# Two transformer layers with rotary causal attention and feed-forward blocks

A Trainium2 kernel in raw Bass, and a series of changes to it. Each change is traced through the code, then its result is given.

The kernel runs two layers over 2048 tokens of width 128, with 16 heads of 8 channels. In each attention layer the queries and keys are projected, rotated on `vector`, split into bf16 pieces on `scalar` and transposed by `stack` on `tensor`, in eight units of two token tiles, and `store` copies them out. The heads then run as four groups of 40 steps. In a step PE forms scores, ACT exponentiates them and PE accumulates the products, while the row maxima of later steps or of the next group are formed `LEAD` steps ahead. Counted semaphores order the engines, `sync` moves stacked rows by DMA, and banks 4, 5 and 7 rotate among scores, turned maxima and turned outputs under `bank_free`.

## The inputs

The reference program's inputs, by name, type and shape:

~~~text
L0_attn_x: float32 [1, 2048, 128]
L0_attn_w_qkv: float32 [128, 384]
L0_attn_w_o: float32 [128, 128]
L0_attn_log_scale: float32 [16]
L0_ffn_w1: float32 [512, 128]
L0_ffn_b1: float32 [512]
L0_ffn_w2: float32 [128, 512]
L0_ffn_b2: float32 [128]
L1_attn_W_q: float32 [128, 128]
L1_attn_W_k: float32 [128, 128]
L1_attn_W_v: float32 [128, 128]
L1_attn_W_o: float32 [128, 128]
L1_ffn_w_gate: int32 [384, 128]
L1_ffn_w_up: int32 [384, 128]
L1_ffn_w_down: int32 [128, 384]
~~~

## The kernel

This version passes the check below. Parts that the changes do not touch are left out, as marked.

~~~python
from contextlib import ExitStack
import numpy as np
import concourse.bass as bass
from concourse import mybir
FP32, BF16, I32 = mybir.dt.float32, mybir.dt.bfloat16, mybir.dt.int32
ALU = mybir.AluOpType
ACT = mybir.ActivationFunctionType
AX = mybir.AxisListType
P = 128
T, D = 2048, 128
H, DH = 16, 8
NT = T // P
BLK = 512
TPB = BLK // P
NB = T // BLK
TPU = 2
NU = NT // TPU
HG = 4
NG = H // HG
ROWS = 64
MROW = 48
VW = 32
HID0, HID1 = 512, 384
C0, C1 = HID0 // P, HID1 // P
EPS = 1e-5
SCALE = float(DH) ** -0.5
NEG = -1e30
FIRST = [sum(TPB * (q + 1) for q in range(b)) for b in range(NB + 1)]
STEPS = FIRST[NB]
LEAD = 20
LAG = 2
NSLOT = 16
S_BANKS, E_BANKS, O_BANK, X_BANK = 0, 4, 6, 7
AT_BANKS, WO_BANKS = (0, 1, 2, 4), (3, 3, 3, 5)
TURNING = (4, 5, 7)
def block_of(step):
    return max(b for b in range(NB) if FIRST[b] <= step)
# ... lines 38 to 46 left out
    def __init__(self, eng, sem):
        self.eng, self.sem, self.n = eng, sem, 0
# ... lines 49 to 56 left out
def build(nc, x_in, w_qkv, w_o0, log_scale, w1, b1, w2, b2, w_q, w_k, w_v, w_o1, w_gate, w_up, w_down, out):
    ctx = ExitStack()
    with ctx:
        def sb(name, shape, dt):
            return ctx.enter_context(nc.sbuf_tensor(name, shape, dt))
        def sem(name):
            return ctx.enter_context(nc.semaphore(name))
        X = sb("x_res", [P, NT, D], FP32)
        XN = sb("x_norm", [P, NT, D], FP32)
        ATT = XN
        VX = sb("v_all", [P, NT, H, DH + 1], FP32)
        QKA = sb("q_and_k_all", [P, 2, H // 2, T], BF16)
        QA, KA = QKA[:, 0], QKA[:, 1]
# ... lines 70 to 72 left out
        VG = sb("v_group", [P, NT, HG, VW], FP32)
        WORK = sb("work", [P, 11264], FP32)
        SIN = sb("sin", [P, 2, NT, H * DH // 2], FP32)
        COS = sb("cos", [P, 2, NT, H * DH // 2], FP32)
        WQKV = sb("w_qkv_sb", [P, 2, 3 * D], FP32)
        WO = sb("w_o_sb", [P, 2, D], FP32)
        W1T = sb("w1_t", [P, HID0], FP32)
        W2T = sb("w2_t", [P, C0, D], FP32)
        WGT = sb("w_gate_t", [P, HID1], FP32)
        WUT = sb("w_up_t", [P, HID1], FP32)
        WDT = sb("w_down_t", [P, C1, D], FP32)
        B1 = sb("b1_sb", [P, C0], FP32)
        B2 = sb("b2_sb", [P, D], FP32)
        IDF = sb("ident_f", [P, P], FP32)
        IDB = sb("ident_b", [P, P], BF16)
        CM = sb("causal_b", [P, P], BF16)
        STAT = sb("ln_stat", [P, NT, 6], FP32)
        MV = sb("ln_mv", [P, NT, 2], FP32)
        VAR = sb("ln_var", [P, NT], FP32)
        ROOT = sb("ln_root", [P, NT], FP32)
        RSTD = sb("ln_rstd", [P, NT], FP32)
        MX = sb("max_parts", [P, NB, TPB, HG], FP32)
        NM = sb("neg_max", [P, TPB * HG], FP32)
        NR = sb("neg_max_rest", [P, 2, TPB * HG], FP32)
        MP = sb("neg_max_bf", [P, TPB, HG, 3], BF16)
        MT = sb("neg_max_rows", [HG * 3, 2, BLK], BF16)
        RD = sb("o_recip", [P, TPB, HG], FP32)
        PS = ctx.enter_context(nc.psum_tensor("ps", [P, 8, 512], FP32))
        def bank(n):
            return PS[:, n, :]
        def bank_bf(n):
            return PS[:, n, :].bitcast(BF16)
        def work(at, n):
            return WORK[:, at:at + n]
        PR = WORK[:, 0:NSLOT * BLK].rearrange("p (s n) -> p s n", s=NSLOT)
        OT = work(NSLOT * BLK, BLK)
# ... lines 109 to 121 left out
        POSI = sb("positions_i", [P, NT], I32)
        POSF = sb("positions_f", [P, NT], FP32)
        TH0 = sb("angles_unscaled", [P, NT, DH // 2], FP32)
        ESC = sb("exp_log_scale", [P, H], FP32)
        AL = sb("mean_abs", [P, 2, C0], FP32)
        SG1, SG2 = SIN[:, 1].rearrange("p i m -> p (i m)")[:, 0:512], COS[:, 1].rearrange("p i m -> p (i m)")[:, 0:512]
        WI = [w.rearrange("p (c n) -> p c n", c=C1) for w in (WGT[:, :], WUT[:, :])] + [WDT[:, :, :]]
        TURNED = [[WQKV[:, 1, n * P:(n + 1) * P] for n in range(3)] + [WO[:, 1, :]],
                  [W1T[:, n * P:(n + 1) * P] for n in range(C0)], [W2T[:, n, :] for n in range(C0)],
                  *[[w[:, n, :] for n in range(C1)] for w in WI]]
        def load_inputs(sp):
            for b in range(NB):
                sp.dma_start(X[:, TPB * b:TPB * (b + 1), :],
                             x_in[0, BLK * b:BLK * (b + 1), :].rearrange("(i p) d -> p i d", p=P)).then_inc(ld_x[b], 16)
                if b == 0:
                    sp.dma_start(WQKV[:, 0, :], w_qkv).then_inc(ld_qkv, 16)
            sp.dma_start(W1T[:, :].rearrange("p (c d) -> p c d", c=C0),
                         w1.rearrange("(c p) d -> p c d", p=P)).then_inc(ld_w, 16)
            sp.dma_start(W2T[:, :, :], w2.rearrange("p (c n) -> p c n", c=C0)).then_inc(ld_w, 16)
            for n, w in enumerate((w_gate, w_up)):
                sp.dma_start(WI[n].bitcast(I32), w.rearrange("(c p) d -> p c d", p=P)).then_inc(ld_w, 16)
            sp.dma_start(WI[2].bitcast(I32), w_down.rearrange("p (c n) -> p c n", c=C1)).then_inc(ld_w, 16)
            for n, w in enumerate((w_q, w_k, w_v, w_o1)):
                sp.dma_start(TURNED[0][n], w).then_inc(ld_w, 16)
            sp.dma_start(WO[:, 0, :], w_o0).then_inc(ld_w, 16)
        def load_biases(act):
            act.dma_start(ESC[:, :], log_scale.rearrange("(a n) -> a n", a=1).broadcast_to([P, H])).then_inc(ld_b, 16)
            act.wait_ge(ld_b, 16)
            act.activation(ESC[:, :], ESC[:, :], ACT.Exp).then_inc(scale_ready, 1)
            act.dma_start(B1[:, :], b1.rearrange("(c p) -> p c", p=P), allow_slow_non_contiguous=True).then_inc(ld_b, 16)
            act.dma_start(B2[:, :], b2.rearrange("(a n) -> a n", a=1).broadcast_to([P, D])).then_inc(ld_b, 16)
# ... lines 153 to 162 left out
        def angles(eng, link, layer):
            th, k = (v[:, layer].rearrange("p i m -> p (i m)") for v in (SIN, COS))
            if layer == 0:
                link(eng.tensor_copy(POSF[:, :], POSI[:, :]))
            for f in range(DH // 2):
                ins = eng.tensor_scalar(TH0[:, :, f], POSF[:, :], (inv0, inv1)[layer][f], None, ALU.mult)
                last = link.mark(ins)
            eng.wait_ge(link.sem, last)
            th4 = th.rearrange("p (i h f) -> p i h f", i=NT, h=H)
            t0 = TH0[:, :, :].unsqueeze(2).broadcast_to([P, NT, H, DH // 2])
            if layer == 0:
                eng.wait_ge(scale_ready, 1)
                e = ESC[:, :].unsqueeze(1).unsqueeze(3).broadcast_to([P, NT, H, DH // 2])
                link(eng.tensor_tensor(th4, t0, e, ALU.mult))
            else:
                link(eng.tensor_copy(th4, t0))
            magic = 1.5 * 2.0 ** 23
            link(eng.tensor_scalar(k, th, float(1 / (2 * np.pi)), magic, ALU.mult, ALU.add))
            eng.tensor_scalar(k, k, magic, None, ALU.subtract).then_inc(turns_ready, 1)
        def reduce_angles(dve, link, layer):
            th, k = (v[:, layer].rearrange("p i m -> p (i m)") for v in (SIN, COS))
            dve.wait_ge(turns_ready, layer + 1)
            c1 = 6.28125
            c2 = float(np.float32(np.round((2 * np.pi - c1) * 2 ** 21) / 2 ** 21))
            c3 = float(np.float32(2 * np.pi - c1 - c2))
            for c in (c1, c2, c3):
                link(dve.scalar_tensor_tensor(out=th, in0=k, scalar=-c, in1=th, op0=ALU.mult, op1=ALU.add))
            dve.tensor_scalar(th, th, 3.1415925, -3.1415925, ALU.min, ALU.max).then_inc(theta_ready, 1)
        def sines(act, layer):
            th, k = (v[:, layer].rearrange("p i m -> p (i m)") for v in (SIN, COS))
            act.wait_ge(theta_ready, layer + 1)
            act.activation(k, th, ACT.Sin, scale=0.5).then_inc(sin_ready, 1)
            act.activation(th, th, ACT.Sin).then_inc(sin_ready, 1)
# ... lines 196 to 228 left out
        def keep_weights(dve, n):
            dve.wait_ge(w_turned, n + 1)
            if n == 0:
                dve.tensor_copy(WQKV[:, 1, :], PS[:, 0, 0:3 * D])
                dve.tensor_copy(WO[:, 1, :], PS[:, 0, 3 * D:4 * D]).then_inc(w_kept, 1)
            else:
                dst = (W1T[:, :], W2T[:, :, :].rearrange("p c n -> p (c n)"), WGT[:, :], WUT[:, :],
                       WDT[:, :, :].rearrange("p c n -> p (c n)"))[n - 1]
                dve.tensor_copy(dst, PS[:, n % 4, 0:dst.shape[1]]).then_inc(w_kept, 1)
        def row_statistics(dve, link, blocks, var_ready, loaded=None):
            ts = slice(TPB * blocks[0], TPB * (blocks[-1] + 1))
            for b in blocks:
                if loaded:
                    dve.wait_ge(loaded[b], 16)
                for i in range(TPB * b, TPB * (b + 1)):
                    n = link.mark(dve.bn_stats(STAT[:, i, :], X[:, i, :]))
            dve.wait_ge(link.sem, n)
            for i in range(ts.start, ts.stop):
                m = link.mark(dve.bn_aggr(MV[:, i, :], STAT[:, i, :]))
            dve.wait_ge(link.sem, m)
            dve.tensor_scalar(VAR[:, ts], MV[:, ts, 1], EPS, None, ALU.add).then_inc(var_ready, 1)
        def root(act, n, blocks, var_ready, root_ready):
            ts = slice(TPB * blocks[0], TPB * (blocks[-1] + 1))
            act.wait_ge(var_ready, n)
            act.activation(ROOT[:, ts], VAR[:, ts], ACT.Sqrt).then_inc(root_ready, 1)
        def invert_roots(dve, link, n, blocks, root_ready):
            ts = slice(TPB * blocks[0], TPB * (blocks[-1] + 1))
            dve.wait_ge(root_ready, n)
            link(dve.reciprocal(RSTD[:, ts], ROOT[:, ts]))
            link(dve.tensor_tensor(ROOT[:, ts], RSTD[:, ts], RSTD[:, ts], ALU.mult))
            link(dve.tensor_tensor(ROOT[:, ts], ROOT[:, ts], VAR[:, ts], ALU.mult))
            link(dve.tensor_scalar(ROOT[:, ts], ROOT[:, ts], -0.5, 1.5, ALU.mult, ALU.add))
            link(dve.tensor_tensor(RSTD[:, ts], RSTD[:, ts], ROOT[:, ts], ALU.mult))
        def normalise_rows(dve, b):
            for i in range(TPB * b, TPB * (b + 1)):
                last = dve.tensor_scalar(XN[:, i, :], X[:, i, :], MV[:, i, 0:1], RSTD[:, i:i + 1],
                                         ALU.subtract, ALU.mult)
            return last
        def attention(layer):
            L = f"l{layer}_"
# ... lines 269 to 276 left out
            pv_done, o_kept, o_turned = sem(L + "pv_done"), sem(L + "o_kept"), sem(L + "o_turned")
            recip, o_ready, normed = sem(L + "recip"), normalised[layer], att_normed[layer]
            turned, kept = sem(L + "xn_turned"), sem(L + "xn_kept")
            qkv_ready, qk_kept, v_kept = sem(L + "qkv_ready"), sem(L + "qk_kept"), sem(L + "v_kept")
            chain, rotated, rest1, rest2 = sem(L + "op_chain"), sem(L + "rotated"), sem(L + "rest1"), sem(L + "rest2")
            high, mid, low, doubled = sem(L + "high"), sem(L + "mid"), sem(L + "low"), sem(L + "doubled")
            edge, stacked, stored = sem(L + "edge"), sem(L + "stacked"), sem(L + "stacks_stored")
            QK = work(0, NU * 512).rearrange("p (u t a n) -> p u t a n", u=NU, t=TPU, a=2)
            ROT = [work(4096 + 512 * n, 512) for n in range(2)]
            tmp = [work(5120 + 256 * n, 256).rearrange("p (a t m) -> p t a m", t=TPU, a=2) for n in range(4)]
            R1, R2 = work(6144, 512), work(6656, 512)
            ASM = [work(7168 + 2048 * n, 2048).bitcast(BF16).rearrange("p (a t h c) -> p a t h c", t=TPU, a=2, h=H)
                   for n in range(2)]
            XNV = VG[:, :, :, :].rearrange("p i j c -> p (i j c)")
            def rows_of(v):
                return v.rearrange("p (r d) -> p r d", d=DH)
            def asm_rows(u, n):
                return ASM[u % 2].rearrange("p a t h c -> p (a t h) c")[:, :, DH * n:DH * (n + 1)]
            def part(u, a, n):
                return ASM[u % 2][:, a].rearrange("p t h c -> p (t h) c")[:, :, DH * n:DH * (n + 1)]
            def words(u, a):
                return ASM[u % 2][:, a].rearrange("p t h c -> p (t h) c").bitcast(I32)\
                    .rearrange("p r (n w) -> p r n w", w=DH // 2)
            BESIDE = {2: range(0, 2), 3: range(2, 4), 4: range(4, 5), 5: range(5, 6), 6: range(6, 9), 7: range(9, 12)}
            BEHIND = range(12, LEAD)
            M_END = {FIRST[b + 1] - 1: b for b in range(NB)}
            PREPARE = 22
            TURN_WEIGHTS = {23: (0,), 28: (1, 2, 3), 29: (4, 5)}
            TURN_ATT, PROJECT_ATT = {31: 0, 33: 1, 35: 2}, {32: 0, 34: 1, 36: 2}
            M_TURN, O_TURN, O_KEEP = 1, 4, 2
            def max_step(t):
                b = block_of(t)
                c, q = divmod(t - FIRST[b], TPB)
                return b, c, q, (BLK if c < b else P * (q + 1))
            def exp_step(s):
                b = block_of(s)
                kt = s - FIRST[b]
                return b, kt, P * max(0, kt - TPB * b)
            def beside(g, s, nxt):
                return (g, s + LEAD) if s < LEAD else (nxt, s - LEAD) if nxt is not None else None
            def maxima_ended(g, s, nxt, ago):
                t = s + LEAD - ago
                who, t = (g, t) if t < STEPS else (nxt, t - STEPS)
                return (who, M_END[t]) if t in M_END and who is not None else None
            def block_ended(g, s, prev, ago):
                t = s - ago
                who, t = (g, t) if t >= 0 else (prev, t + STEPS)
                return (who, M_END[t]) if t in M_END and who is not None else None
            def drive(eng, step):
                for s in range(LEAD):
                    step(0, s, None, None)
                with eng.Fori(0, NG - 1) as g:
                    for s in range(LEAD, STEPS):
                        step(g, s, None, g + 1)
                    for s in range(LEAD):
                        step(g + 1, s, g, None)
                for s in range(LEAD, STEPS):
                    step(NG - 1, s, None, None)
            def wait_for(eng, sem, value):
                if not (isinstance(value, int) and value <= 0):
                    if eng.engine in (mybir.EngineType.Pool, mybir.EngineType.SP):
                        wait(eng, sem, value)
                    else:
                        eng.wait_ge(sem, value)
            USES = []
# ... lines 342 to 351 left out
            def out_bank(b):
                return turning_bank(FIRST[b + 1] - 1 + O_TURN, "out", b)
            def bank_free(g, s, kind, n, prev):
                at = USES.index((s, kind, n)) - len(TURNING)
                while True:
                    if at < 0 and prev is None:
                        return e_done, 0
                    s, kind, n = USES[at % len(USES)]
                    before = 0 if at >= 0 else -1
                    if kind == "exp":
                        return e_done, g * (4 * STEPS) + (before * 4 * STEPS + 4 * s + n + 1)
                    if kind == "max":
                        ahead = 1 if s >= LEAD + M_TURN else 0
                        if not (isinstance(g, int) and g + before + ahead == NG):
                            return m_kept, g * NB + ((before + ahead) * NB + n + 1)
                    if kind == "out":
                        behind = 1 if s < O_TURN else 0
                        if not (isinstance(g, int) and g + before - behind < 0):
                            return o_ready, g * NB + ((before - behind) * NB + n + 1)
                    at -= len(TURNING)
            def sync(sp):
                if layer == 0:
                    load_inputs(sp)
                def load_max(g, b):
                    cols = slice(BLK * b, BLK * (b + 1))
                    for j in range(HG):
                        rows = slice(ROWS * (j % 2), ROWS * (j % 2) + 32)
# ... lines 379 to 393 left out
                for b in range(NB):
                    sp.wait_ge(stored, 8 * (b + 1))
                    load_max(0, b)
                    if b == NB - 1:
# ... lines 398 to 401 left out
                with sp.Fori(0, NG - 1) as g:
                    write_max(g, 2)
                    for b in range(NB):
                        wait_for(sp, s_full, g * (2 * STEPS) + 2 * (FIRST[NB - 1] + TPB * (b + 1)))
                        load_max(g + 1, b)
                    write_max(g, 3)
                    for b in range(NB):
                        wait_for(sp, e_full, g * (4 * STEPS) + 4 * (FIRST[NB - 1] + TPB * (b + 1)))
                        load_exp(g + 1, b)
                        if b < 2:
# ... lines 412 to 414 left out
                for b in range(NB):
                    sp.wait_ge(p1_loaded[b], 64 * NG)
                    sp.wait_ge(p2_loaded[b], 48 * NG)
                    sp.wait_ge(m_written[b], 64 * NG)
            def tensor(pe):
                def maxima(g, t, pairs=(0, 1)):
                    b, c, q, w = max_step(t)
                    if t == FIRST[b] and 0 in pairs:
                        wait_for(pe, p1_loaded[b], g * 64 + 64)
                    at = P * (TPB * b + q)
                    for pair in pairs:
                        wait_for(pe, s_read, g * (2 * STEPS) + (2 * t + pair - 1))
                        for j in (2 * pair, 2 * pair + 1):
                            rows = slice(32 * j, 32 * j + 32)
                            last = pe.matmul(PS[:, S_BANKS + j, 0:w], QK1[rows, 0, at:at + P],
                                             QK1[rows, 1, BLK * c:BLK * c + w], start=True, stop=(c < b))
                        if c == b:
                            for j in (2 * pair, 2 * pair + 1):
                                last = pe.matmul(PS[:, S_BANKS + j, w - P:w], IDB[:, :], CM[:, :],
                                                 start=False, stop=True)
                        last.then_inc(s_full, 1)
                def turn_max(g, b, at=None):
                    wait_for(pe, mp_ready, g * NB + (b + 1))
                    if at is None:
                        wait_for(pe, m_kept, b)
                    else:
                        wait_for(pe, *bank_free(*at))
                    for q in range(TPB):
                        last = pe.transpose(bank_bf(max_bank(g, b))[0:3 * HG, q * P:(q + 1) * P],
                                            MP[:, q, :, :].rearrange("p j n -> p (j n)"), IDB[:, :])
                    last.then_inc(m_turned, 1)
                def scores(g, s, j, prev):
# ... lines 447 to 451 left out
                    pe.matmul(PS[:, turning_bank(s, "exp", j), 0:BLK - q0], K2[:, j, kt * P:(kt + 1) * P],
                              Q2[:, j // 2, BLK * b + q0:BLK * (b + 1)], start=True, stop=True).then_inc(e_full, 1)
                def product(g, s):
                    b, kt, q0 = exp_step(s)
                    if kt == 0:
                        wait_for(pe, o_kept, g * NB + b)
                        wait_for(pe, v_loaded, g * NB + (b + 1))
                    wait_for(pe, e_done, g * (4 * STEPS) + 4 * (s + 1))
                    if kt >= TPB * b:
                        wait_for(pe, masked, g * NT + (kt + 1))
# ... lines 462 to 465 left out
                    last.then_inc(pv_done, 1)
                def turn_output(g, b, at=None):
                    wait_for(pe, o_kept, g * NB + (b + 1))
                    if at is not None:
                        wait_for(pe, *bank_free(*at))
                    for q in range(TPB):
                        last = pe.transpose(PS[:, out_bank(b), q * P:(q + 1) * P], OT[:, q * P:(q + 1) * P], IDF[:, :])
                    last.then_inc(o_turned, 1)
                def lead(g, t):
                    maxima(g, t)
                    if t - M_TURN in M_END:
                        turn_max(g, M_END[t - M_TURN])
                def step(g, s, prev, nxt):
                    at = beside(g, s, nxt)
                    scores(g, s, 0, prev)
                    if at:
                        maxima(*at, (0,))
                    scores(g, s, 1, prev)
                    if s >= LAG:
                        product(g, s - LAG)
                    elif prev is not None:
                        product(prev, STEPS + s - LAG)
                    scores(g, s, 2, prev)
                    if at:
                        maxima(*at, (1,))
                    scores(g, s, 3, prev)
                    if who := maxima_ended(g, s, nxt, M_TURN):
                        turn_max(*who, (g, s, "max", who[1], prev))
                    if who := block_ended(g, s, prev, O_TURN):
                        turn_output(*who, (g, s, "out", who[1], prev))
                    if isinstance(g, int) and g == NG - 1 and s >= LEAD:
                        if s == PREPARE:
                            pe.wait_ge(s_read, NG * 2 * STEPS)
                        if layer == 0:
                            for n in TURN_WEIGHTS.get(s, ()):
                                turn_weights(pe, n)
                        if s in TURN_ATT:
                            pe.wait_ge(w_kept, len(TURNED))
                            turn_attention(pe, layer, TURN_ATT[s])
                        if s in PROJECT_ATT:
                            project_attention(pe, layer, PROJECT_ATT[s])
# ... lines 507 to 522 left out
                def stack(u):
                    pe.wait_ge(low, u + 1)
                    pe.wait_ge(doubled, u + 1)
                    pe.wait_ge(edge, min(4, 3 + u))
                    for f in range(4):
                        n = 4 * u + f
                        if n >= 3:
                            pe.wait_ge(stored, n - 2)
                        for k in range(4):
                            for t in range(TPU):
                                h = 8 * (f % 2) + 2 * k
                                last = pe.transpose(
                                    bank_bf(E_BANKS + n % 3)[:, (TPU * k + t) * P:(TPU * k + t + 1) * P],
                                    ASM[u % 2][:, f // 2, t, h:h + 2, :].rearrange("p h c -> p (h c)"), IDB[:, :])
                        last.then_inc(stacked, 1)
                pe.wait_ge(ident_ready, 3)
                turn(0)
# ... lines 540 to 548 left out
                    if u == 0:
                        for n in range(4, NU):
                            project(n)
                    stack(u)
                    for t in BESIDE.get(u, ()):
                        lead(0, t)
                for t in BEHIND:
                    lead(0, t)
                pe.wait_ge(stored, 4 * NU)
                pe.wait_ge(m_kept, 2)
                drive(pe, step)
                for s in range(STEPS - LAG, STEPS):
                    product(NG - 1, s)
                pe.wait_ge(o_ready, NG * NB - 1)
                pe.wait_ge(m_kept, NG * NB)
                turn_output(NG - 1, NB - 1)
            def vector(dve):
                def reduce(g, t):
# ... lines 567 to 569 left out
                    for pair in range(2):
                        wait_for(dve, s_full, g * (2 * STEPS) + (2 * t + pair + 1))
                        dve.tensor_reduce(MX[:, c, q, 2 * pair:2 * pair + 2],
                                          PS[:, S_BANKS + 2 * pair:S_BANKS + 2 * pair + 2, 0:w], AX.X, ALU.max)\
                           .then_inc(s_read, 1)
                    if t in M_END:
                        wait_for(dve, s_read, g * (2 * STEPS) + 2 * (t + 1))
                        wait_for(dve, mp_ready, g * NB + b)
                        dve.tensor_reduce(NM[:, :], MX[:, 0:b + 1, :, :].rearrange("p c q j -> p (q j) c"),
                                          AX.X, ALU.max, negate=True).then_inc(nm_ready, 1)
                def keep_max(g, b):
                    wait_for(dve, m_turned, g * NB + (b + 1))
                    before = g * 64 + (64 if b >= 2 else 0)
                    wait_for(dve, m_written[(b - 2) % NB], before)
                    dve.tensor_copy(MT[:, b % 2, :], bank_bf(max_bank(g, b))[0:3 * HG, 0:BLK]).then_inc(m_kept, 1)
                def normalise(g, b):
                    wait_for(dve, o_turned, g * NB + (b + 1))
                    o = bank(out_bank(b)).rearrange("p (q j c) -> p q j c", q=TPB, j=HG)
                    dve.reciprocal(RD[:, :, :], o[:, :, :, DH]).then_inc(recip, 1)
                    wait_for(dve, recip, g * NB + (b + 1))
                    dst = ATT[:, TPB * b:TPB * (b + 1), bass.ds(g * (HG * DH), HG * DH)]
                    dve.tensor_tensor(dst.rearrange("p q (j d) -> p q j d", d=DH), o[:, :, :, 0:DH],
                                      RD[:, :, :].unsqueeze(3).broadcast_to([P, TPB, HG, DH]), ALU.mult)\
                       .then_inc(o_ready, 1)
                def lead(g, t):
                    reduce(g, t)
                    if t - M_TURN in M_END:
                        keep_max(g, M_END[t - M_TURN])
                def step(g, s, prev, nxt):
                    if at := beside(g, s, nxt):
                        reduce(*at)
                    if at := maxima_ended(g, s, nxt, M_TURN):
                        keep_max(*at)
                    if at := block_ended(g, s, prev, O_TURN):
                        normalise(*at)
                    if isinstance(g, int) and g == NG - 1 and s >= LEAD:
                        if layer == 0 and s == PREPARE:
                            prepare_weights(dve, Chain(dve, dve_chain))
                        if layer == 0 and s == max(TURN_WEIGHTS):
                            for n in range(len(TURNED)):
                                keep_weights(dve, n)
                        if s in PROJECT_ATT:
                            keep_attention(dve, layer, PROJECT_ATT[s])
                            add_attention(dve, link, layer, PROJECT_ATT[s])
                def rotate(u):
                    dve.wait_ge(qk_kept, u + 1)
                    x1, x2 = (QK[:, u].rearrange("p t a (m two) -> p t a m two", two=2)[:, :, :, :, n] for n in (0, 1))
                    y1, y2 = (ROT[u % 2].rearrange("p (a t m two) -> p t a m two", a=2, t=TPU, two=2)[:, :, :, :, n]
                              for n in (0, 1))
                    cos, sin = (v[:, layer, TPU * u:TPU * (u + 1), :].unsqueeze(2).broadcast_to([P, TPU, 2, D // 2])
                                for v in (COS, SIN))
                    if u >= 1:
                        dve.wait_ge(rotated, u)
                    dve.tensor_tensor(tmp[0], x1, cos, ALU.mult)
                    dve.tensor_tensor(tmp[1], x2, sin, ALU.mult)
                    dve.tensor_tensor(tmp[2], x1, sin, ALU.mult)
                    link(dve.tensor_tensor(tmp[3], x2, cos, ALU.mult))
                    dve.tensor_tensor(y1, tmp[0], tmp[1], ALU.subtract)
                    dve.tensor_tensor(y2, tmp[2], tmp[3], ALU.add).then_inc(rotated, 1)
                link = Chain(dve, chain)
                if layer == 0:
                    row_statistics(dve, link, range(NB), var_ready[0], ld_x)
                    reduce_angles(dve, link, 0)
                    invert_roots(dve, link, 1, range(NB), root_ready[0])
                    for b in range(NB):
                        normalise_rows(dve, b).then_inc(normed, 1)
                else:
                    invert_roots(dve, link, 2, (NB - 1,), root_ready[2])
                    normalise_rows(dve, NB - 1).then_inc(normed, 1)
                if layer == 0:
                    cosines(dve, link, 0)
                dve.wait_ge(tables, layer + 1)
                rotate(0)
                for u in range(NU):
                    dve.wait_ge(high, u + 1)
                    dve.tensor_tensor(rows_of(R1), rows_of(ROT[u % 2]), asm_rows(u, 0), ALU.subtract).then_inc(rest1, 1)
                    if u + 1 < NU:
                        rotate(u + 1)
                    dve.wait_ge(mid, u + 1)
                    if u >= 1:
                        dve.wait_ge(low, u)
                    dve.tensor_tensor(rows_of(R2), rows_of(R1), asm_rows(u, 3), ALU.subtract).then_inc(rest2, 1)
                    for t in BESIDE.get(u - 1, ()):
                        lead(0, t)
# ... lines 654 to 657 left out
            def scalar(act):
                def keep_output(g, b):
                    wait_for(act, pv_done, g * STEPS + FIRST[b + 1])
                    wait_for(act, o_turned, g * NB + b)
                    act.activation(OT[:, :], bank(O_BANK), ACT.Copy).then_inc(o_kept, 1)
                def step(g, s, prev, nxt):
                    b, kt, q0 = exp_step(s)
                    wait_for(act, pv_done, g * STEPS + (s - NSLOT // HG + 1))
                    for j in range(HG):
                        e = 4 * s + j
                        wait_for(act, e_full, g * (4 * STEPS) + (e + 1))
                        act.activation(PR[:, e % NSLOT, 0:BLK - q0], PS[:, turning_bank(s, "exp", j), 0:BLK - q0],
                                       ACT.Exp, scale=SCALE).then_inc(e_done, 1)
                        if j == 1 and (at := block_ended(g, s, prev, O_KEEP)):
                            keep_output(*at)
                def keep_turned(b):
                    act.wait_ge(turned, b + 1)
                    act.activation(XNV[:, BLK * b:BLK * (b + 1)], bank(O_BANK + b % 2), ACT.Copy).then_inc(kept, 1)
                def keep_qkv(u):
                    act.wait_ge(qkv_ready, u + 1)
                    banks = slice(TPU * (u % 2), TPU * (u % 2) + TPU)
                    act.activation(QK[:, u].rearrange("p t a n -> p t (a n)"), PS[:, banks, 0:2 * D], ACT.Copy)\
                       .then_inc(qk_kept, 1)
                    act.activation(VX[:, TPU * u:TPU * (u + 1), :, 0:DH],
                                   PS[:, banks, 2 * D:3 * D].rearrange("p t (h d) -> p t h d", d=DH), ACT.Copy)\
                       .then_inc(v_kept, 1)
                def store(n):
                    u, f = divmod(n, 4)
                    act.wait_ge(stacked, n + 1)
                    dst = (QA, KA)[f // 2][:, 4 * (f % 2):4 * (f % 2) + 4, TPU * P * u:TPU * P * (u + 1)].bitcast(I32)
                    act.copy(dst, PS[:, E_BANKS + n % 3, :].bitcast(I32).rearrange("p (s n) -> p s n", s=4))\
                       .then_inc(stored, 1)
                if layer == 0:
                    load_biases(act)
                if layer == 0:
                    root(act, 1, range(NB), var_ready[0], root_ready[0])
                    sines(act, 0)
                keep_turned(0)
                keep_turned(1)
                if layer == 1:
                    root(act, NB, (NB - 1,), var_ready[2], root_ready[2])
                keep_qkv(0)
                keep_qkv(1)
                keep_turned(2)
                keep_qkv(2)
                keep_qkv(3)
                keep_turned(3)
                for u in range(NU):
                    act.wait_ge(rotated, u + 1)
                    if u >= 2:
                        act.wait_ge(stacked, 4 * (u - 1))
                    act.activation(asm_rows(u, 0), rows_of(ROT[u % 2]), ACT.Copy).then_inc(high, 1)
                    if u >= 1:
                        store(4 * (u - 1))
                        store(4 * (u - 1) + 1)
                    if 2 * u + 5 < NU:
                        keep_qkv(2 * u + 4)
                    act.wait_ge(rest1, u + 1)
                    act.activation(asm_rows(u, 3), rows_of(R1), ACT.Copy).then_inc(mid, 1)
                    if u >= 1:
                        store(4 * (u - 1) + 2)
                        store(4 * (u - 1) + 3)
                    if 2 * u + 5 < NU:
                        keep_qkv(2 * u + 5)
                    act.wait_ge(rest2, u + 1)
                    half = TPU * H
                    act.activation(part(u, 0, 5), rows_of(R2)[:, 0:half, :], ACT.Copy)
                    act.activation(part(u, 1, 4), rows_of(R2)[:, half:, :], ACT.Copy).then_inc(low, 1)
                for f in range(4):
                    store(4 * (NU - 1) + f)
                drive(act, step)
                keep_output(NG - 1, NB - 1)
            def gpsimd(pool):
# ... lines 731 to 733 left out
                def split_max(g, b):
# ... lines 735 to 738 left out
                    wait_for(pool, nm_chain, g * (4 * NB) + (4 * b + 1))
                    pool.tensor_tensor(NR[:, 0, :], NM[:, :], mp[:, :, 0], ALU.subtract).then_inc(nm_chain, 1)
                    wait_for(pool, nm_chain, g * (4 * NB) + (4 * b + 2))
                    pool.tensor_copy(mp[:, :, 1], NR[:, 0, :]).then_inc(nm_chain, 1)
                    wait_for(pool, nm_chain, g * (4 * NB) + (4 * b + 3))
                    pool.tensor_tensor(NR[:, 1, :], NR[:, 0, :], mp[:, :, 1], ALU.subtract).then_inc(nm_chain, 1)
                    wait_for(pool, nm_chain, g * (4 * NB) + (4 * b + 4))
                    pool.tensor_copy(mp[:, :, 2], NR[:, 1, :]).then_inc(mp_ready, 1)
                def lead(g, t):
                    if t in M_END:
                        split_max(g, M_END[t])
                def step(g, s, prev, nxt):
                    b, kt, q0 = exp_step(s)
                    n = s - LAG - 1 - FIRST[NB - 1]
                    if n > 0 and n % TPB == 0 and nxt is not None:
                        wait_for(pool, pv_done, g * STEPS + (s - LAG - 1))
                        load_v(nxt, n // TPB - 1)
                    if s == LAG and prev is not None:
                        wait_for(pool, pv_done, g * STEPS)
                        load_v(g, NB - 1)
                    if kt >= TPB * b:
                        wait_for(pool, e_done, g * (4 * STEPS) + 4 * (s + 1))
                        v = PR[:, 4 * s % NSLOT:4 * s % NSLOT + HG, 0:P]
                        pool.affine_select(out=v, in_=v, compare_op=ALU.is_ge, fill=0.0, base=0,
                                           pattern=[[0, HG], [1, P]], channel_multiplier=-1).then_inc(masked, 1)
                    if at := maxima_ended(g, s, nxt, 0):
                        split_max(*at)
# ... lines 766 to 770 left out
                    pool.wait_ge(normed, 1)
                if layer == 0:
                    constants(pool)
                    first = Chain(pool, pool_chain)
                    first.n = 4
                    angles(pool, first, 0)
                for n in range(2):
                    pool.memset(ASM[n].bitcast(I32)[:, :, :, :, MROW // 2:ROWS // 2], 0).then_inc(edge, 1)
                for n in range(2):
                    pool.wait_ge(edge, n + 1)
                    pool.memset(ASM[n][:, 1, :, :, MROW:MROW + 3], 1.0).then_inc(edge, 1)
                if layer == 0:
                    pool.memset(K2[:, :, :].bitcast(I32), 0).then_inc(zeroed, 1)
                    pool.memset(VX[:, :, :, DH:DH + 1], 1.0).then_inc(zeroed, 1)
                for u in range(NU):
                    pool.wait_ge(high, u + 1)
                    for a, to in ((0, slice(1, 5, 3)), (1, slice(2, 6, 3))):
                        v = words(u, a)
                        pool.tensor_copy(v[:, :, to, :], v[:, :, 0:1, :].broadcast_to([P, TPU * H, 2, DH // 2]))
                    pool.wait_ge(mid, u + 1)
                    for a, to in ((0, 2), (1, 1)):
                        v = words(u, a)
                        last = pool.tensor_copy(v[:, :, to, :], v[:, :, 3, :])
                    last.then_inc(doubled, 1)
                    for t in BESIDE.get(u - 1, ()):
                        lead(0, t)
                pool.wait_ge(v_kept, NU)
                pool.wait_ge(qkv_ready, NU)
                pool.memset(VG[:, :, :, :], 0.0).then_inc(zeroed, 1)
                pool.wait_ge(zeroed, 3 + layer)
                for b in range(NB):
# ... lines 802 to 806 left out
        AT = work(8704, T)
        def turn_attention(pe, layer, b):
            pe.wait_ge(normalised[layer], (NG - 1) * NB + b + 1)
            for t in range(TPB):
                last = pe.transpose(PS[:, AT_BANKS[b], t * P:(t + 1) * P], ATT[:, TPB * b + t, :], IDF[:, :])
# ... lines 812 to 824 left out
        def add_attention(dve, link, layer, b):
            dve.wait_ge(projected[layer], b + 1)
            x = X[:, TPB * b:TPB * (b + 1), :].rearrange("p t d -> p (t d)")
            dve.tensor_tensor(x, x, bank(WO_BANKS[b]), ALU.add).then_inc(added[layer], 1)
            dve.wait_ge(added[layer], b + 1)
            row_statistics(dve, link, (b,), var_ready[2 * layer + 1])
        def feed_forward(layer):
            L = f"l{layer}_"
# ... lines 833 to 838 left out
            XNT = VG[:, :, :, :].rearrange("p i j c -> p (i j c)")
            HT = [work(2048 + 512 * n, 512) for n in range(2 * nh)]
            GT = [work(6144 + 512 * n, 512) for n in range(2)]
            def tensor(pe):
# ... lines 843 to 849 left out
                def up(b):
# ... lines 851 to 854 left out
                    for c in range(nh):
                        for k, w in enumerate((W1T,) if layer == 0 else (WGT, WUT)):
                            n = ((1, 2)[layer]) * (nh * b + c) + k
                            if n >= 4:
                                pe.wait_ge(hid_done if layer == 0 or k else gate_done,
                                           n - 3 if layer == 0 else (n - 4) // 2 + 1)
                            pe.matmul(bank(n % 4), w[:, c * P:(c + 1) * P], xs, start=True, stop=True).then_inc(hid_full, 1)
# ... lines 862 to 953 left out
            def sync(sp):
                if layer == 1:
                    for b in range(NB):
                        sp.wait_ge(x_done, b + 1)
                        sp.dma_start(out[0, BLK * b:BLK * (b + 1), :].rearrange("(i p) d -> p i d", p=P),
                                     X[:, TPB * b:TPB * (b + 1), :]).then_inc(stored, 16)
                    sp.wait_ge(stored, 16 * NB)
# ... lines 961 to 984 left out
_INS = ['L0_attn_x', 'L0_attn_w_qkv', 'L0_attn_w_o', 'L0_attn_log_scale', 'L0_ffn_w1', 'L0_ffn_b1', 'L0_ffn_w2',
        'L0_ffn_b2', 'L1_attn_W_q', 'L1_attn_W_k', 'L1_attn_W_v', 'L1_attn_W_o', 'L1_ffn_w_gate', 'L1_ffn_w_up',
        'L1_ffn_w_down']
def kernel(**inputs):
# ... lines 989 to 994 left out
    for name in _INS:
        a = _np.ascontiguousarray(inputs[name])
        arrays[f"in_{name}"] = a
        args.append(nc.dram_tensor(f"in_{name}", a.shape, _mybir.dt.from_np(a.dtype), kind="ExternalInput").ap())
    args.append(nc.dram_tensor("out_x", (1, T, D), _mybir.dt.float32, kind="ExternalOutput").ap())
# ... lines 1000 to 1003 left out
~~~

## The check

Each version is built for the chip and then run in the instruction-level simulator with its race detector on. The run must end, and the outputs must be finite and agree with the reference within bounds. A version can fail by a data race (a PSUM bank conflict among them), a semaphore race, a deadlock, NaN or inf, wrong values, a read of memory that it has not written, or a refusal by the build. The simulator fills memory that was never written with NaN and refuses most reads of bytes that still belong to an earlier tile.

## Change 1, to the kernel above

~~~diff
--- before.py
+++ after.py
@@ -297,13 +297,13 @@
             def words(u, a):
                 return ASM[u % 2][:, a].rearrange("p t h c -> p (t h) c").bitcast(I32)\
                     .rearrange("p r (n w) -> p r n w", w=DH // 2)
-            BESIDE = {2: range(0, 2), 3: range(2, 4), 4: range(4, 5), 5: range(5, 6), 6: range(6, 9), 7: range(9, 12)}
+            BESIDE = {2: range(0, 1), 3: range(1, 3), 4: range(3, 4), 5: range(4, 6), 6: range(6, 8), 7: range(8, 12)}
             BEHIND = range(12, LEAD)
             M_END = {FIRST[b + 1] - 1: b for b in range(NB)}
             PREPARE = 22
             TURN_WEIGHTS = {23: (0,), 28: (1, 2, 3), 29: (4, 5)}
             TURN_ATT, PROJECT_ATT = {31: 0, 33: 1, 35: 2}, {32: 0, 34: 1, 36: 2}
-            M_TURN, O_TURN, O_KEEP = 1, 4, 2
+            M_TURN, O_TURN, O_KEEP = 2, 4, 2
             def max_step(t):
                 b = block_of(t)
                 c, q = divmod(t - FIRST[b], TPB)
~~~

The change moves some `lead` steps to later units in `BESIDE` and raises `M_TURN` from 1 to 2, so each maximum is transposed and kept one step later. Two things are to be checked: whether every `lead` step can obtain its `p1_loaded[b]` without the engines waiting in a circle, and whether `bank_free` names the last reader of each turning bank at the new `turn_max` steps.

`scalar` makes the four `store` calls of unit u − 1 in iteration u, ahead of that iteration's `low` u + 1. `sync` issues `load_max(0, b)` after `sp.wait_ge(stored, 8 * (b + 1))`, so blocks 0, 1 and 2 need iterations 2, 4 and 6. `maxima` waits `p1_loaded[b]` at t = 0, 4 and 12, now after `stack(2)`, after `stack(5)` and in `BEHIND`. `stack(u)` waits `low` u + 1 first, so `stored` has reached 8, 16 and 24 before PE asks. For u up to 6, `vector` reduces the steps of `BESIDE[u]` in iteration u + 1, behind `mid` u + 2, which asks PE for `stack(u)` at most, so `s_read` closes no circle either.

`maxima_ended` tests t = s + 18. Ends 23 and 39 of g fall at s = 5 and 21; ends 3 and 11 of `nxt` fall at s = 25 and 33. `ahead` becomes 1 at `LEAD + M_TURN`, 22. A `max` entry thus yields `m_kept` counts 3 and 4 of g, then 1 and 2 of the next group, which `keep_max` raises once its copy has read the bank. The lead turns, t = 5 and 13, are kept before `pe.wait_ge(m_kept, 2)` lets `drive` start.

Verdict: it passes the check.

Result: the version passed the check.

## Change 2, to the kernel above

~~~diff
--- before.py
+++ after.py
@@ -28,6 +28,7 @@
 FIRST = [sum(TPB * (q + 1) for q in range(b)) for b in range(NB + 1)]
 STEPS = FIRST[NB]
 LEAD = 20
+HEAD = STEPS - LEAD
 LAG = 2
 NSLOT = 16
 S_BANKS, E_BANKS, O_BANK, X_BANK = 0, 4, 6, 7
@@ -313,7 +314,7 @@
                 kt = s - FIRST[b]
                 return b, kt, P * max(0, kt - TPB * b)
             def beside(g, s, nxt):
-                return (g, s + LEAD) if s < LEAD else (nxt, s - LEAD) if nxt is not None else None
+                return (g, s + LEAD) if s < HEAD else (nxt, s - HEAD) if nxt is not None else None
             def maxima_ended(g, s, nxt, ago):
                 t = s + LEAD - ago
                 who, t = (g, t) if t < STEPS else (nxt, t - STEPS)
@@ -323,14 +324,14 @@
                 who, t = (g, t) if t >= 0 else (prev, t + STEPS)
                 return (who, M_END[t]) if t in M_END and who is not None else None
             def drive(eng, step):
-                for s in range(LEAD):
+                for s in range(HEAD):
                     step(0, s, None, None)
                 with eng.Fori(0, NG - 1) as g:
-                    for s in range(LEAD, STEPS):
+                    for s in range(HEAD, STEPS):
                         step(g, s, None, g + 1)
-                    for s in range(LEAD):
+                    for s in range(HEAD):
                         step(g + 1, s, g, None)
-                for s in range(LEAD, STEPS):
+                for s in range(HEAD, STEPS):
                     step(NG - 1, s, None, None)
             def wait_for(eng, sem, value):
                 if not (isinstance(value, int) and value <= 0):
@@ -361,7 +362,7 @@
                     if kind == "exp":
                         return e_done, g * (4 * STEPS) + (before * 4 * STEPS + 4 * s + n + 1)
                     if kind == "max":
-                        ahead = 1 if s >= LEAD + M_TURN else 0
+                        ahead = 1 if s >= HEAD + M_TURN else 0
                         if not (isinstance(g, int) and g + before + ahead == NG):
                             return m_kept, g * NB + ((before + ahead) * NB + n + 1)
                     if kind == "out":
@@ -493,7 +494,7 @@
                         turn_max(*who, (g, s, "max", who[1], prev))
                     if who := block_ended(g, s, prev, O_TURN):
                         turn_output(*who, (g, s, "out", who[1], prev))
-                    if isinstance(g, int) and g == NG - 1 and s >= LEAD:
+                    if isinstance(g, int) and g == NG - 1 and s >= HEAD:
                         if s == PREPARE:
                             pe.wait_ge(s_read, NG * 2 * STEPS)
                         if layer == 0:
@@ -602,7 +603,7 @@
                         keep_max(*at)
                     if at := block_ended(g, s, prev, O_TURN):
                         normalise(*at)
-                    if isinstance(g, int) and g == NG - 1 and s >= LEAD:
+                    if isinstance(g, int) and g == NG - 1 and s >= HEAD:
                         if layer == 0 and s == PREPARE:
                             prepare_weights(dve, Chain(dve, dve_chain))
                         if layer == 0 and s == max(TURN_WEIGHTS):
@@ -629,10 +630,11 @@
                 link = Chain(dve, chain)
                 if layer == 0:
                     row_statistics(dve, link, range(NB), var_ready[0], ld_x)
-                    reduce_angles(dve, link, 0)
                     invert_roots(dve, link, 1, range(NB), root_ready[0])
                     for b in range(NB):
                         normalise_rows(dve, b).then_inc(normed, 1)
+                        if b == 0:
+                            reduce_angles(dve, link, 0)
                 else:
                     invert_roots(dve, link, 2, (NB - 1,), root_ready[2])
                     normalise_rows(dve, NB - 1).then_inc(normed, 1)
@@ -642,6 +644,8 @@
                 rotate(0)
                 for u in range(NU):
                     dve.wait_ge(high, u + 1)
+                    if u >= 1:
+                        dve.wait_ge(rest2, u)
                     dve.tensor_tensor(rows_of(R1), rows_of(ROT[u % 2]), asm_rows(u, 0), ALU.subtract).then_inc(rest1, 1)
                     if u + 1 < NU:
                         rotate(u + 1)
@@ -687,12 +691,17 @@
                     dst = (QA, KA)[f // 2][:, 4 * (f % 2):4 * (f % 2) + 4, TPU * P * u:TPU * P * (u + 1)].bitcast(I32)
                     act.copy(dst, PS[:, E_BANKS + n % 3, :].bitcast(I32).rearrange("p (s n) -> p s n", s=4))\
                        .then_inc(stored, 1)
+                def write_high(u):
+                    act.wait_ge(rotated, u + 1)
+                    if u >= 2:
+                        act.wait_ge(stacked, 4 * (u - 1))
+                    act.activation(asm_rows(u, 0), rows_of(ROT[u % 2]), ACT.Copy).then_inc(high, 1)
                 if layer == 0:
                     load_biases(act)
+                    root(act, 1, range(NB), var_ready[0], root_ready[0])
+                keep_turned(0)
                 if layer == 0:
-                    root(act, 1, range(NB), var_ready[0], root_ready[0])
                     sines(act, 0)
-                keep_turned(0)
                 keep_turned(1)
                 if layer == 1:
                     root(act, NB, (NB - 1,), var_ready[2], root_ready[2])
@@ -700,13 +709,10 @@
                 keep_qkv(1)
                 keep_turned(2)
                 keep_qkv(2)
+                write_high(0)
                 keep_qkv(3)
                 keep_turned(3)
                 for u in range(NU):
-                    act.wait_ge(rotated, u + 1)
-                    if u >= 2:
-                        act.wait_ge(stacked, 4 * (u - 1))
-                    act.activation(asm_rows(u, 0), rows_of(ROT[u % 2]), ACT.Copy).then_inc(high, 1)
                     if u >= 1:
                         store(4 * (u - 1))
                         store(4 * (u - 1) + 1)
@@ -719,6 +725,8 @@
                         store(4 * (u - 1) + 3)
                     if 2 * u + 5 < NU:
                         keep_qkv(2 * u + 5)
+                    if u + 1 < NU:
+                        write_high(u + 1)
                     act.wait_ge(rest2, u + 1)
                     half = TPU * H
                     act.activation(part(u, 0, 5), rows_of(R2)[:, 0:half, :], ACT.Copy)
~~~

The change introduces `HEAD` for the step at which the next group's maxima begin, moves `reduce_angles` and `sines` later, and issues each high copy earlier through `write_high`. Two things are to be checked: whether `write_high(u + 1)` ahead of the `low` copies leaves no circle among `rotated`, `stacked` and `stored`, and whether `R1` is overwritten only after its readers for unit `u` have finished.

In iteration u, `scalar` makes four `store` calls for unit u − 1, then `write_high(u + 1)`, then `low` u + 1. The last of those stores waits `stacked` 4u, the same count that `write_high(u + 1)` asks for. `stack(u - 1)` needs `low` u, `doubled` u and `stored` up to 4u − 3; the first of the four stores raises that last count. `rotated` u + 2 comes from `rotate(u + 1)`, which `vector` issues straight after `rest1` u + 1. Its `qk_kept` copies stand before the loop or in iterations 0 and 1. `write_high(0)` needs `rotated` 1, for which `rotate(0)` asks `qk_kept` 1; `keep_qkv(0)` and, in layer 0, `sines` stand ahead of it on `scalar`. Nothing here needs `low` u + 1, so no circle exists.

`R1` is read by the mid copy on `scalar` and by the `rest2` subtraction on `vector`. `vector` waits `mid` u + 1 before that subtraction. `high` u + 2 no longer follows `scalar`'s wait on `rest2` u + 1, but the next iteration now has `dve.wait_ge(rest2, u)`, which asks for exactly that count. `R1` is rewritten behind both readers.

Verdict: it passes the check.

Result: the version passed the check.

## Change 3, on top of change 2

~~~diff
--- before.py
+++ after.py
@@ -27,7 +27,7 @@
 NEG = -1e30
 FIRST = [sum(TPB * (q + 1) for q in range(b)) for b in range(NB + 1)]
 STEPS = FIRST[NB]
-LEAD = 20
+LEAD = 19
 HEAD = STEPS - LEAD
 LAG = 2
 NSLOT = 16
@@ -304,7 +304,7 @@
             PREPARE = 22
             TURN_WEIGHTS = {23: (0,), 28: (1, 2, 3), 29: (4, 5)}
             TURN_ATT, PROJECT_ATT = {31: 0, 33: 1, 35: 2}, {32: 0, 34: 1, 36: 2}
-            M_TURN, O_TURN, O_KEEP = 1, 4, 2
+            M_TURN, O_TURN, O_KEEP = 2, 4, 2
             def max_step(t):
                 b = block_of(t)
                 c, q = divmod(t - FIRST[b], TPB)
@@ -630,11 +630,10 @@
                 link = Chain(dve, chain)
                 if layer == 0:
                     row_statistics(dve, link, range(NB), var_ready[0], ld_x)
+                    reduce_angles(dve, link, 0)
                     invert_roots(dve, link, 1, range(NB), root_ready[0])
                     for b in range(NB):
                         normalise_rows(dve, b).then_inc(normed, 1)
-                        if b == 0:
-                            reduce_angles(dve, link, 0)
                 else:
                     invert_roots(dve, link, 2, (NB - 1,), root_ready[2])
                     normalise_rows(dve, NB - 1).then_inc(normed, 1)
@@ -644,8 +643,6 @@
                 rotate(0)
                 for u in range(NU):
                     dve.wait_ge(high, u + 1)
-                    if u >= 1:
-                        dve.wait_ge(rest2, u)
                     dve.tensor_tensor(rows_of(R1), rows_of(ROT[u % 2]), asm_rows(u, 0), ALU.subtract).then_inc(rest1, 1)
                     if u + 1 < NU:
                         rotate(u + 1)
@@ -691,17 +688,12 @@
                     dst = (QA, KA)[f // 2][:, 4 * (f % 2):4 * (f % 2) + 4, TPU * P * u:TPU * P * (u + 1)].bitcast(I32)
                     act.copy(dst, PS[:, E_BANKS + n % 3, :].bitcast(I32).rearrange("p (s n) -> p s n", s=4))\
                        .then_inc(stored, 1)
-                def write_high(u):
-                    act.wait_ge(rotated, u + 1)
-                    if u >= 2:
-                        act.wait_ge(stacked, 4 * (u - 1))
-                    act.activation(asm_rows(u, 0), rows_of(ROT[u % 2]), ACT.Copy).then_inc(high, 1)
                 if layer == 0:
                     load_biases(act)
+                if layer == 0:
                     root(act, 1, range(NB), var_ready[0], root_ready[0])
+                    sines(act, 0)
                 keep_turned(0)
-                if layer == 0:
-                    sines(act, 0)
                 keep_turned(1)
                 if layer == 1:
                     root(act, NB, (NB - 1,), var_ready[2], root_ready[2])
@@ -709,10 +701,13 @@
                 keep_qkv(1)
                 keep_turned(2)
                 keep_qkv(2)
-                write_high(0)
                 keep_qkv(3)
                 keep_turned(3)
                 for u in range(NU):
+                    act.wait_ge(rotated, u + 1)
+                    if u >= 2:
+                        act.wait_ge(stacked, 4 * (u - 1))
+                    act.activation(asm_rows(u, 0), rows_of(ROT[u % 2]), ACT.Copy).then_inc(high, 1)
                     if u >= 1:
                         store(4 * (u - 1))
                         store(4 * (u - 1) + 1)
@@ -725,8 +720,6 @@
                         store(4 * (u - 1) + 3)
                     if 2 * u + 5 < NU:
                         keep_qkv(2 * u + 5)
-                    if u + 1 < NU:
-                        write_high(u + 1)
                     act.wait_ge(rest2, u + 1)
                     half = TPU * H
                     act.activation(part(u, 0, 5), rows_of(R2)[:, 0:half, :], ACT.Copy)
~~~

The change sets `LEAD` to 19 and `M_TURN` to 2, and restores the earlier order of `reduce_angles`, `sines` and the high copies, dropping `write_high` and the `rest2` wait. Two things are to be checked: whether `beside`, `drive` and `bank_free` agree on the group of each maximum when `HEAD` differs from `LEAD`, and whether `R1` is rewritten only after `rest2` for the previous unit.

`HEAD` is 40 − 19 = 21. `beside` gives t = 19 to 39 of g for s = 0 to 20, and t = 0 to 18 of `nxt` for s = 21 to 39. `drive` supplies `nxt` from 21, and the lead steps cover 0 to 18 for group 0, so all 40 maxima occur once per group. With t = s + 17, blocks 2 and 3 of g are turned at s = 6 and 22, and blocks 0 and 1 of `nxt` at s = 26 and 34. `HEAD + M_TURN` is 23, so `ahead` is 0 for 22 and 1 for 26, as `maxima_ended` decides. Block 3 is turned before its scores begin at `FIRST[3]`, 24.

`R1` for unit u is read by the mid copy and the `rest2` subtraction. `vector` waits `mid` u + 1 itself. Before it rewrites `R1` it waits `high` u + 2, and `scalar` again raises that only in its next iteration, after `act.wait_ge(rest2, u + 1)`. Both readers have finished.

Verdict: it passes the check.

Result: the version passed the check.

## Change 4, on top of change 2

~~~diff
--- before.py
+++ after.py
@@ -298,13 +298,14 @@
             def words(u, a):
                 return ASM[u % 2][:, a].rearrange("p t h c -> p (t h) c").bitcast(I32)\
                     .rearrange("p r (n w) -> p r n w", w=DH // 2)
-            BESIDE = {2: range(0, 2), 3: range(2, 4), 4: range(4, 5), 5: range(5, 6), 6: range(6, 9), 7: range(9, 12)}
+            BESIDE = {2: range(0, 1), 3: range(1, 3), 4: range(3, 4), 5: range(4, 6), 6: range(6, 8), 7: range(8, 12)}
             BEHIND = range(12, LEAD)
+            WARM, WARM0 = 8, 0
             M_END = {FIRST[b + 1] - 1: b for b in range(NB)}
             PREPARE = 22
             TURN_WEIGHTS = {23: (0,), 28: (1, 2, 3), 29: (4, 5)}
             TURN_ATT, PROJECT_ATT = {31: 0, 33: 1, 35: 2}, {32: 0, 34: 1, 36: 2}
-            M_TURN, O_TURN, O_KEEP = 1, 4, 2
+            M_TURN, O_TURN, O_KEEP = 2, 4, 2
             def max_step(t):
                 b = block_of(t)
                 c, q = divmod(t - FIRST[b], TPB)
@@ -472,8 +473,14 @@
                     for q in range(TPB):
                         last = pe.transpose(PS[:, out_bank(b), q * P:(q + 1) * P], OT[:, q * P:(q + 1) * P], IDF[:, :])
                     last.then_inc(o_turned, 1)
+                def stay_warm(n):
+                    for _ in range(n):
+                        pe.matmul(PS[:, O_BANK, 0:P], IDB[:, :], CM[:, :], start=True, stop=True)
                 def lead(g, t):
-                    maxima(g, t)
+                    maxima(g, t, (0,))
+                    stay_warm(WARM if t >= 12 else WARM0)
+                    maxima(g, t, (1,))
+                    stay_warm(WARM if t >= 12 else WARM0)
                     if t - M_TURN in M_END:
                         turn_max(g, M_END[t - M_TURN])
                 def step(g, s, prev, nxt):
@@ -553,6 +560,7 @@
                     stack(u)
                     for t in BESIDE.get(u, ()):
                         lead(0, t)
+                pe.wait_ge(stored, 4 * NU)
                 for t in BEHIND:
                     lead(0, t)
                 pe.wait_ge(stored, 4 * NU)
~~~

The change shifts `BESIDE`, raises `M_TURN` to 2, splits each `lead` maximum by pair with `stay_warm` matmuls between, and adds a `stored` wait before `BEHIND`. Two things are to be checked: whether bank `O_BANK` holds nothing still to be read whenever `stay_warm` writes it, and whether the `lead` steps at their new units can proceed without a circle of waits across the engines.

`stay_warm` gets a count of 8 only for t >= 12, so it writes only in `BEHIND`; elsewhere `WARM0` is 0. Bank 6 is read by `store(n)` with n % 3 equal to 2, the last being n = 29. `pe.wait_ge(stored, 4 * NU)` now asks for 32, one for every `store`, so all those copies are complete. The bank's next use is `product`, also on PE, and `keep_output` reads it only after `pv_done`. The Trainium skill, "TensorE: Matmul & The Clock Gate", states that matmuls start and complete in program order, so the scratch values land first, and `product` starts over them as it already did over what `stack` left in that bank.

The `p1_loaded` waits fall at t = 0 after `stack(2)`, t = 4 after `stack(5)`, and t = 12. They need `stored` 8, 16 and 24, which `scalar` reaches ahead of `low` 3, 5 and 7, while those stacks wait `low` 3 and 6. The split keeps the `s_read` counts 2t − 1 and 2t. For u up to 6, `vector` reduces the steps of `BESIDE[u]` in iteration u + 1, behind `mid` u + 2, which asks PE for `stack(u)` at most. The new wait needs `stacked` 32 from `stack(7)`, earlier on PE. No circle closes.

Verdict: it passes the check.

Result: the version passed the check.

## Change 5, on top of change 3

~~~diff
--- before.py
+++ after.py
@@ -27,7 +27,7 @@
 NEG = -1e30
 FIRST = [sum(TPB * (q + 1) for q in range(b)) for b in range(NB + 1)]
 STEPS = FIRST[NB]
-LEAD = 19
+LEAD = 18
 HEAD = STEPS - LEAD
 LAG = 2
 NSLOT = 16
@@ -304,7 +304,7 @@
             PREPARE = 22
             TURN_WEIGHTS = {23: (0,), 28: (1, 2, 3), 29: (4, 5)}
             TURN_ATT, PROJECT_ATT = {31: 0, 33: 1, 35: 2}, {32: 0, 34: 1, 36: 2}
-            M_TURN, O_TURN, O_KEEP = 2, 4, 2
+            M_TURN, O_TURN, O_KEEP = 1, 4, 2
             def max_step(t):
                 b = block_of(t)
                 c, q = divmod(t - FIRST[b], TPB)
@@ -494,7 +494,7 @@
                         turn_max(*who, (g, s, "max", who[1], prev))
                     if who := block_ended(g, s, prev, O_TURN):
                         turn_output(*who, (g, s, "out", who[1], prev))
-                    if isinstance(g, int) and g == NG - 1 and s >= HEAD:
+                    if isinstance(g, int) and g == NG - 1 and s >= LEAD:
                         if s == PREPARE:
                             pe.wait_ge(s_read, NG * 2 * STEPS)
                         if layer == 0:
~~~

The change lowers `LEAD` to 18 and `M_TURN` to 1, and gates the last group's extra work in `tensor` by `LEAD`, while `vector` keeps `HEAD`. Two things are to be checked: whether the two gates admit the same weight and attention steps on both engines, and whether `mp_ready` and the bank given by `bank_free` can be had at each `turn_max` step.

The test `isinstance(g, int) and g == NG - 1` holds only in `drive`'s last loop, since the `Fori` body passes a loop variable and the first loop passes 0. That last loop runs `range(HEAD, STEPS)`, which is 22 to 39. PE's `s >= LEAD`, 18, and DVE's `s >= HEAD` therefore admit the same steps. `PREPARE` at 22, the weight turns from 23 and the attention steps 31 to 36 all lie inside. The wait for `s_read` 320 at s = 22 can be met, because t = 39 of the last group was issued at s = 21.

With t = s + 17, maxima are turned at s = 6 and 22 for g and at 26 and 34 for `nxt`. Pool calls `split_max` with an `ago` of 0, at s = 5, 21, 25 and 33, one step earlier, so `mp_ready` does not depend on the turn. `HEAD + M_TURN` is 23, so `ahead` separates 22 from 26 and each `max` entry names its own `keep_max` count. An `exp` entry names an `e_done` for scores that PE has already issued.

Verdict: it passes the check.

Result: the version passed the check.

## Change 6, on top of change 4

~~~diff
--- before.py
+++ after.py
@@ -560,7 +560,6 @@
                     stack(u)
                     for t in BESIDE.get(u, ()):
                         lead(0, t)
-                pe.wait_ge(stored, 4 * NU)
                 for t in BEHIND:
                     lead(0, t)
                 pe.wait_ge(stored, 4 * NU)
~~~

The change removes the wait on `stored` for all units that stood in `tensor` before the `BEHIND` loop, leaving the same wait after that loop. Two things are to be checked: whether every `stack` result in bank `O_BANK` has been copied by `store` before `stay_warm` writes that bank, and whether `maxima` in the `BEHIND` steps still waits for the `QK1` columns it reads.

`stack(7)` writes n = 28, 29, 30 and 31 into bank `E_BANKS + n % 3`: 5, 6, 4 and 5. So n = 29 lies in bank 6, `O_BANK`, and `store(29)` on `scalar` reads it. `stack` waits `stored` n − 2; the largest value is 29 at n = 31, which covers `store(0)` to `store(28)`. Next on PE are leads t = 8 to 11, with `WARM0` of 0. At t = 12 the first `maxima` waits `p1_loaded[2]`, behind `stored` 24 in `sync`, and `s_read` 23 from `vector`. Neither carries `stored` 30. Then `stay_warm(8)` writes bank 6 while `store(29)` may be unfinished.

The `QK1` columns stay guarded: t = 12 is `FIRST[2]` and still waits `p1_loaded[2]`, and steps 12 to 19 use blocks 0 to 2 only.

The remaining `pe.wait_ge(stored, 4 * NU)` follows the loop, too late for these writes. The Trainium skill, "PSUM — Partial Sum Buffer", states that a TensorE write and a ScalarE read in one bank and quadrant collide without arbitration. The two accesses race.

Verdict: it fails with a data race.

Result: the version failed with a data race.

~~~text
PsumBankConflict: PSUM bank conflict (core 0): PE WRITE(ps) and the earlier Activation READ(ps) both use PSUM bank 6, partitions 0-31, and nothing orders them: the earlier instruction is Activation instruction #89 and engine PE is only synchronized with Activation instructions through #88. Two engines may not access one 2048-byte PSUM bank within the same 32-partition quadrant at the same time, reads included and whether or not their bytes overlap (here partitions 0-127 on Activation and 0-127 on PE): the bank is one single-ported RAM per partition and the hardware does not arbitrate. On trn2 the NEFF runs to completion and NRT reports TRAINIUM_NC_ERROR_TYPE_PSUM_COLLISION (NRT_EXEC_COMPLETED_WITH_ERR, code 1004), a colliding read can return corrupted data and a colliding Activation or DVE write is mostly dropped; measured for every pairing of a PE write, an Activation read or write and a DVE read or write in one block, clean across quadrants and across banks. Order the two with a semaphore wait, or put them on different banks. (neuron-cc's scheduler fences such pairs, in a pass concourse does not run; Tile serializes the accesses to each PSUM bank.)
[cut]
~~~
